# Embedding gathers, bilinear feature-pair products and a three-layer MLP

A Trainium2 kernel in raw Bass, and a series of changes to it. Each change is traced through the code, then its result is given.

The kernel gathers 32 embedding tables on `gpsimd`, transposes each pair of fields on `tensor` into `turned`, and lets `scalar` and `vector` split the result into a rounded high part and a residual low part in the three slots of `stack`. Pair weights arrive in 32 chunks of `w_raw`; `scalar` makes `w_hi`, and `vector` for the first chunks or `gpsimd` for the rest makes `w_lo`. For each of 128 units `tensor` multiplies weights by `stack` into `left`, `vector` multiplies that by the other field in `xt`, and `tensor` sums the products through `selector` into `zsum`. Four blocks of `zsum` plus the dense rows form `z`, which three matmul layers turn into the output. Every queue runs its own static program, and counting semaphores such as `left_done`, `x_lo_done` and `w_lo_dve` order the queues and free the ring slots.

## The inputs

The reference program's inputs, by name, type and shape:

~~~text
dense_ctx: float32 [512, 16]
ids: int32 [512, 32]
tbl_0: float32 [1250, 64]
tbl_1: float32 [12500, 64]
tbl_2: float32 [125000, 64]
tbl_3: float32 [12500, 64]
tbl_4: float32 [1000, 64]
tbl_5: float32 [1250, 64]
tbl_6: float32 [1000, 64]
tbl_7: float32 [1000, 64]
tbl_8: float32 [1250, 64]
tbl_9: float32 [12500, 64]
tbl_10: float32 [12500, 64]
tbl_11: float32 [1250, 64]
tbl_12: float32 [12500, 64]
tbl_13: float32 [125000, 64]
tbl_14: float32 [1000, 64]
tbl_15: float32 [125000, 64]
tbl_16: float32 [1000, 64]
tbl_17: float32 [12500, 64]
tbl_18: float32 [1000, 64]
tbl_19: float32 [12500, 64]
tbl_20: float32 [1000, 64]
tbl_21: float32 [12500, 64]
tbl_22: float32 [1250, 64]
tbl_23: float32 [1250, 64]
tbl_24: float32 [1000, 64]
tbl_25: float32 [1250, 64]
tbl_26: float32 [1000, 64]
tbl_27: float32 [1250, 64]
tbl_28: float32 [1000, 64]
tbl_29: float32 [1250, 64]
tbl_30: float32 [1000, 64]
tbl_31: float32 [1000, 64]
W_top1: float32 [512, 512]
b_top1: float32 [512]
W_top2: float32 [512, 256]
b_top2: float32 [256]
W_top3: float32 [256, 1]
L0_rec_W: float32 [496, 64, 64]
~~~

## The kernel

This version passes the check below.

~~~python
from contextlib import ExitStack
import numpy as np
import concourse.bass as bass
from concourse import mybir
ALU = mybir.AluOpType
ACT = mybir.ActivationFunctionType
F32 = mybir.dt.float32
F32R = mybir.dt.float32r
I32 = mybir.dt.int32
U32 = mybir.dt.uint32
B, F, D = 512, 32, 64
P = 128
DENSE = 16
H1, H2 = 512, 256
BT = B // P
NP = F // 2
BANK = 512
UNITS = []
FIRST = []
for _n in range(NP):
    FIRST.append(len(UNITS))
    UNITS += [(_n, _m) for _m in range(_n)]
    if _n % 2:
        UNITS.append((_n, None))
NU = len(UNITS)
CU = 4
NC = NU // CU
CC = CU * 2 * P
UZ = NU // BT
NZ = NU // UZ
LEFT_BUFS = 3
PROD_BUFS = 4
RAW_BUFS = 3
W_BUFS = 9
STACK_BUFS = 3
ROW_BUFS = 4
DVE_CHUNKS = 12
LEAD_HI = 8
LEAD_LO = 7
LATE = 9
AHEAD = 6
def fields_of(u, half):
    n, m = UNITS[u]
    if m is None:
        k = n - 1 + half
        return 2 * k + 1, (2 * k, None)
    return 2 * n + half, (2 * m, 2 * m + 1)
def pair_index(i, j):
    return i * F - i * (i + 1) // 2 + (j - i - 1)
def z_place(u, half):
    block = 2 * (u % UZ) + half
    return u // UZ, block % 4, block // 4
def transposes_at(n):
    return FIRST[n] if n < LATE else FIRST[n] - AHEAD
def build(nc, a):
    tables = [a[f"tbl_{f}"] for f in range(F)]
    ctx = ExitStack()
    with ctx:
        def sb(name, shape, dt=F32):
            return ctx.enter_context(nc.sbuf_tensor(name, shape, dt))
        def sem(name):
            return ctx.enter_context(nc.semaphore(name))
        ident = sb("ident", [P, P])
        selector = sb("selector", [P, 62])
        ids = sb("ids", [P, BT, F], I32)
        rows = sb("rows", [P, ROW_BUFS, BT, 2, D])
        xt = sb("xt", [P, NP, B])
        stack = sb("stack", [P, STACK_BUFS, 2, B], F32R)
        w_raw = sb("w_raw", [P, RAW_BUFS, CC])
        w_hi = sb("w_hi", [P, W_BUFS, CC], F32R)
        w_lo = sb("w_lo", [P, W_BUFS, CC], F32R)
        prod = sb("prod", [P, PROD_BUFS, 2, B])
        dense = sb("dense", [P, NZ, B])
        z = sb("z", [P, NZ, B])
        w1 = sb("w1", [P, NZ, H1])
        w2 = sb("w2", [P, H1 // P, H2])
        w3 = sb("w3", [P, H2 // P])
        b1 = sb("b1", [P, H1 // P])
        b2 = sb("b2", [P, H2 // P])
        h1 = sb("h1", [P, H1 // P, B])
        h2 = sb("h2", [P, H2 // P, B])
        y = sb("y", [1, B])
        left = ctx.enter_context(nc.psum_tensor("left", [P, LEFT_BUFS, 2, BANK], F32))
        turned = ctx.enter_context(nc.psum_tensor("turned", [P, BANK], F32))
        zsum = ctx.enter_context(nc.psum_tensor("zsum", [P, BANK], F32))
        h1_acc = [left[:, 2, 0, :], left[:, 2, 1, :], left[:, 0, 0, :], left[:, 0, 1, :]]
        h2_acc = [left[:, 1, 0, :], left[:, 1, 1, :]]
        y_acc = turned[0:1, :]
        ids_loaded = sem("ids_loaded")
        raw_loaded = [sem(f"raw_loaded{i}") for i in range(RAW_BUFS)]
        mlp_loaded = sem("mlp_loaded")
        dense_loaded = sem("dense_loaded")
        rows_loaded = [sem(f"rows_loaded{i}") for i in range(ROW_BUFS)]
        y_stored = sem("y_stored")
        ident_zero = sem("ident_zero")
        ident_ready = sem("ident_ready")
        selector_zero = sem("selector_zero")
        selector_ready = sem("selector_ready")
        dense_zero = sem("dense_zero")
        turn_done = sem("turn_done")
        x_hi_done = sem("x_hi_done")
        x_lo_done = sem("x_lo_done")
        w_hi_done = sem("w_hi_done")
        w_lo_dve = sem("w_lo_dve")
        w_lo_pool = sem("w_lo_pool")
        left_done = sem("left_done")
        prod_done = sem("prod_done")
        reduce_done = sem("reduce_done")
        z_done = sem("z_done")
        l1_done = sem("l1_done")
        h1_even = sem("h1_even")
        h1_odd = sem("h1_odd")
        l2_done = sem("l2_done")
        h2_done = sem("h2_done")
        l3_done = sem("l3_done")
        y_done = sem("y_done")
        def wait_w_lo(eng, c):
            if c < DVE_CHUNKS:
                eng.wait_ge(w_lo_dve, c + 1)
            else:
                eng.wait_ge(w_lo_pool, c - DVE_CHUNKS + 1)
        def split_w_lo(eng, c, done):
            eng.wait_ge(w_hi_done, c + 1)
            if c >= W_BUFS:
                eng.wait_ge(left_done, CU * (c - W_BUFS + 1))
            eng.tensor_tensor(w_lo[:, c % W_BUFS, :], w_raw[:, c % RAW_BUFS, :],
                              w_hi[:, c % W_BUFS, :].bitcast(F32), ALU.subtract).then_inc(done, 1)
        block = ctx.enter_context(nc.Block())
        @block.sync
        def _(sp):
            sp.dma_start(ids[:], a["ids"].rearrange("(t p) f -> p t f", p=P)).then_inc(ids_loaded, 16)
            for c in range(NC):
                if c >= RAW_BUFS:
                    wait_w_lo(sp, c - RAW_BUFS)
                for half in range(2):
                    sp.dma_start(w_raw[D * half:D * half + D, c % RAW_BUFS, :],
                                 a["pair_w"][c]).then_inc(raw_loaded[c % RAW_BUFS], 16)
                if c == RAW_BUFS:
                    sp.wait_ge(dense_zero, 1)
                    for k in range(NP):
                        t, g, q = z_place(FIRST[k | 1] + (k | 1), k % 2)
                        r = 32 * g + 2 * q + 1
                        sp.dma_start(dense[r:r + 1, t, :], a["dense_t"][k:k + 1, :]).then_inc(dense_loaded, 16)
                    for dst, name in ((w1, "w_top1"), (w2, "w_top2"), (w3, "w_top3"), (b1, "b_top1"), (b2, "b_top2")):
                        sp.dma_start(dst[:], a[name]).then_inc(mlp_loaded, 16)
            sp.wait_ge(y_done, 1)
            sp.dma_start(a["out"].rearrange("b o -> o b"), y[:]).then_inc(y_stored, 16)
            sp.wait_ge(y_stored, 16)
        @block.gpsimd
        def _(pool):
            pool.memset(ident[:], 0.0).then_inc(ident_zero, 1)
            pool.wait_ge(ident_zero, 1)
            pool.affine_select(out=ident[:], in_=ident[:], compare_op=ALU.not_equal, fill=1.0, base=0,
                               pattern=[[-1, P]], channel_multiplier=1).then_inc(ident_ready, 1)
            pool.wait_ge(ids_loaded, 16)
            def gather(n):
                if n >= ROW_BUFS:
                    pool.wait_ge(turn_done, n - ROW_BUFS + 1)
                for h in range(2):
                    f = 2 * n + h
                    for t in range(BT):
                        pool.indirect_dma_start(
                            out=rows[:, n % ROW_BUFS, t, h, :], out_offset=None, in_=tables[f],
                            in_offset=bass.IndirectOffsetOnAxis(ap=ids[:, t, f:f + 1].bitcast(U32), axis=0),
                        ).then_inc(rows_loaded[n % ROW_BUFS], 16)
            c = DVE_CHUNKS
            for n in range(NP):
                while c < NC and CU * (c - LEAD_LO) + 24 <= FIRST[n]:
                    split_w_lo(pool, c, w_lo_pool)
                    c += 1
                gather(n)
            for c in range(c, NC):
                split_w_lo(pool, c, w_lo_pool)
        @block.scalar
        def _(act):
            def split_w_hi(c):
                act.wait_ge(raw_loaded[c % RAW_BUFS], 32 * (c // RAW_BUFS + 1))
                if c >= W_BUFS:
                    act.wait_ge(left_done, CU * (c - W_BUFS + 1))
                act.activation(w_hi[:, c % W_BUFS, :], w_raw[:, c % RAW_BUFS, :], ACT.Copy).then_inc(w_hi_done, 1)
            def copy_x(n):
                act.wait_ge(turn_done, n + 1)
                if n >= STACK_BUFS:
                    act.wait_ge(left_done, FIRST[n - 1])
                s = n % STACK_BUFS
                act.activation(stack[0:D, s, 0, :], turned[0:D, :], ACT.Copy)
                act.activation(stack[D:P, s, 1, :], turned[D:P, :], ACT.Copy)
                act.activation(xt[:, n, :], turned[:], ACT.Copy).then_inc(x_hi_done, 1)
            c = 0
            for n in range(NP):
                while c < NC and CU * (c - LEAD_HI) <= transposes_at(n):
                    split_w_hi(c)
                    c += 1
                copy_x(n)
            for c in range(c, NC):
                split_w_hi(c)
            act.wait_ge(mlp_loaded, 80)
            for k in (1, 3):
                act.wait_ge(l1_done, k + 1)
                act.activation(h1[:, k, :], h1_acc[k], ACT.Relu, bias=b1[:, k:k + 1]).then_inc(h1_odd, 1)
        @block.vector
        def _(dve):
            dve.memset(selector[:], 0.0).then_inc(selector_zero, 1)
            dve.memset(dense[:], 0.0).then_inc(dense_zero, 1)
            dve.wait_ge(selector_zero, 1)
            dve.memset(selector[0:D, 30:31], 1.0)
            dve.memset(selector[D:P, 31:32], 1.0).then_inc(selector_ready, 1)
            def split_x_lo(n):
                dve.wait_ge(x_hi_done, n + 1)
                s = n % STACK_BUFS
                dve.tensor_tensor(stack[D:P, s, 0, :], xt[0:D, n, :], stack[0:D, s, 0, :].bitcast(F32), ALU.subtract)
                dve.tensor_tensor(stack[0:D, s, 1, :], xt[D:P, n, :], stack[D:P, s, 1, :].bitcast(F32),
                                  ALU.subtract).then_inc(x_lo_done, 1)
            def multiply(u):
                n, m = UNITS[u]
                dve.wait_ge(left_done, u + 1)
                if u >= PROD_BUFS:
                    dve.wait_ge(reduce_done, (u - PROD_BUFS) // 2 + 1)
                other = xt[:, n - 1:n + 1, :] if m is None else xt[:, m:m + 1, :].to_broadcast([P, 2, B])
                dve.tensor_tensor(prod[:, u % PROD_BUFS, :, :], left[:, u % LEFT_BUFS, :, :], other,
                                  ALU.mult).then_inc(prod_done, 1)
            def copy_z(t):
                if t == 0:
                    dve.wait_ge(dense_loaded, 16 * NP)
                dve.wait_ge(reduce_done, UZ // 2 * (t + 1))
                dve.tensor_tensor(z[:, t, :], zsum[:], dense[:, t, :], ALU.add).then_inc(z_done, 1)
            c = 0
            n = 0
            for u in range(NU):
                while c < DVE_CHUNKS and CU * (c - LEAD_LO) <= u:
                    split_w_lo(dve, c, w_lo_dve)
                    c += 1
                while n < NP and transposes_at(n) <= u:
                    split_x_lo(n)
                    n += 1
                multiply(u)
                if u % UZ == 3 and u > UZ:
                    copy_z(u // UZ - 1)
            copy_z(NZ - 1)
            dve.wait_ge(mlp_loaded, 80)
            for k in (0, 2):
                dve.wait_ge(l1_done, k + 1)
                dve.tensor_scalar(h1[:, k, :], h1_acc[k], b1[:, k:k + 1], 0.0, ALU.add, ALU.max).then_inc(h1_even, 1)
            for k in range(H2 // P):
                dve.wait_ge(l2_done, k + 1)
                dve.tensor_scalar(h2[:, k, :], h2_acc[k], b2[:, k:k + 1], 0.0, ALU.add, ALU.max).then_inc(h2_done, 1)
            dve.wait_ge(l3_done, 1)
            dve.tensor_copy(y[:], y_acc).then_inc(y_done, 1)
        @block.tensor
        def _(pe):
            def transpose_x(n):
                pe.wait_ge(rows_loaded[n % ROW_BUFS], 16 * 2 * BT * (n // ROW_BUFS + 1))
                if n == 0:
                    pe.wait_ge(ident_ready, 1)
                else:
                    pe.wait_ge(x_hi_done, n)
                for t in range(BT):
                    mm = pe.transpose(turned[:, P * t:P * t + P],
                                      rows[:, n % ROW_BUFS, t, :, :].rearrange("p h d -> p (h d)"), ident[:])
                mm.then_inc(turn_done, 1)
            def left_products(u):
                n, m = UNITS[u]
                c = u // CU
                if u % CU == 0:
                    pe.wait_ge(w_hi_done, c + 1)
                    wait_w_lo(pe, c)
                if u == FIRST[n]:
                    pe.wait_ge(x_lo_done, n + 1)
                if u >= LEFT_BUFS:
                    pe.wait_ge(prod_done, u - LEFT_BUFS + 1)
                for half in range(2):
                    j, _ = fields_of(u, half)
                    moving = stack[:, (j // 2) % STACK_BUFS, j % 2, :]
                    col = P * (2 * (u % CU) + half)
                    out = left[:, u % LEFT_BUFS, half, :]
                    pe.matmul(out, w_hi[:, c % W_BUFS, col:col + P], moving, start=True, stop=False)
                    mm = pe.matmul(out, w_lo[:, c % W_BUFS, col:col + P], moving, start=False, stop=True)
                mm.then_inc(left_done, 1)
            def reduce(pair):
                pe.wait_ge(prod_done, 2 * pair + 2)
                t = 2 * pair // UZ
                if 2 * pair % UZ == 0 and t:
                    pe.wait_ge(z_done, t)
                for u in (2 * pair, 2 * pair + 1):
                    for half in range(2):
                        _, g, q = z_place(u, half)
                        mm = pe.matmul(zsum[32 * g:32 * g + 32, :], selector[:, 30 - 2 * q:62 - 2 * q],
                                       prod[:, u % PROD_BUFS, half, :], start=(q == 0), stop=(q == 15),
                                       tile_position=(0, 32 * g))
                mm.then_inc(reduce_done, 1)
            def layer1(k, tiles, last=False):
                for t in tiles:
                    mm = pe.matmul(h1_acc[k], w1[:, t, P * k:P * k + P], z[:, t, :],
                                   start=(t == 0), stop=(t == NZ - 1))
                if last:
                    mm.then_inc(l1_done, 1)
            n = 0
            for u in range(NU):
                while n < NP and transposes_at(n) <= u:
                    transpose_x(n)
                    n += 1
                if u == 0:
                    pe.wait_ge(selector_ready, 1)
                left_products(u)
                if u % 2 and u > 1:
                    reduce(u // 2 - 1)
            pe.wait_ge(mlp_loaded, 80)
            pe.wait_ge(z_done, NZ - 1)
            pe.wait_ge(prod_done, NU - 2)
            layer1(0, range(NZ - 1))
            layer1(1, range(NZ - 1))
            reduce(NU // 2 - 1)
            layer1(2, range(NZ - 1))
            layer1(3, range(NZ - 1))
            pe.wait_ge(z_done, NZ)
            for k in range(H1 // P):
                layer1(k, [NZ - 1], last=True)
            for o in range(H2 // P):
                for k in range(H1 // P):
                    if o == 0:
                        pe.wait_ge(h1_odd if k % 2 else h1_even, k // 2 + 1)
                    mm = pe.matmul(h2_acc[o], w2[:, k, P * o:P * o + P], h1[:, k, :],
                                   start=(k == 0), stop=(k == H1 // P - 1))
                mm.then_inc(l2_done, 1)
            for k in range(H2 // P):
                pe.wait_ge(h2_done, k + 1)
                mm = pe.matmul(y_acc, w3[:, k:k + 1], h2[:, k, :], start=(k == 0), stop=(k == H2 // P - 1))
            mm.then_inc(l3_done, 1)
def kernel(**inputs):
    import concourse.bacc as bacc
    from concourse.bass_utils import run_bass_kernel_spmd
    w = np.asarray(inputs["L0_rec_W"])
    order = [pair_index(i, fields_of(u, half)[0]) if i is not None else len(w)
             for u in range(NU) for half in range(2) for i in fields_of(u, half)[1]]
    padded = np.concatenate([w.transpose(0, 2, 1), np.zeros((1, D, D), w.dtype)])
    pair_w = padded[np.array(order)].reshape(NC, 4 * CU, D, D).transpose(0, 2, 1, 3).reshape(NC, D, CC)
    w_top1 = np.asarray(inputs["W_top1"])
    row_of = np.zeros((P, NZ), np.int64)
    for u in range(NU):
        for half in range(2):
            t, g, q = z_place(u, half)
            j, outs = fields_of(u, half)
            for o, i in enumerate(outs):
                row_of[32 * g + 2 * q + o, t] = len(w) + j // 2 if i is None else pair_index(i, j)
    arrays = {f"tbl_{f}": np.asarray(inputs[f"tbl_{f}"]) for f in range(F)}
    arrays["ids"] = np.asarray(inputs["ids"])
    arrays["pair_w"] = pair_w
    arrays["dense_t"] = np.asarray(inputs["dense_ctx"]).T
    arrays["w_top1"] = w_top1[row_of]
    arrays["w_top2"] = np.asarray(inputs["W_top2"]).reshape(H1 // P, P, H2).transpose(1, 0, 2)
    arrays["w_top3"] = np.asarray(inputs["W_top3"]).reshape(H2 // P, P).T
    arrays["b_top1"] = np.asarray(inputs["b_top1"]).reshape(H1 // P, P).T
    arrays["b_top2"] = np.asarray(inputs["b_top2"]).reshape(H2 // P, P).T
    arrays = {k: np.ascontiguousarray(v) for k, v in arrays.items()}
    nc = bacc.Bacc("TRN2", target_bir_lowering=False, num_devices=1)
    aps = {k: nc.dram_tensor(f"{k}_dram", v.shape, mybir.dt.from_np(v.dtype), kind="ExternalInput").ap()
           for k, v in arrays.items()}
    aps["out"] = nc.dram_tensor("out_dram", (B, 1), F32, kind="ExternalOutput").ap()
    build(nc, aps)
    arrays = {f"{k}_dram": v for k, v in arrays.items()}
    return run_bass_kernel_spmd(nc, [arrays], core_ids=[0]).results[0]["out_dram"]
~~~

## The check

Each version is built for the chip and then run in the instruction-level simulator with its race detector on. The run must end, and the outputs must be finite and agree with the reference within bounds. A version can fail by a data race (a PSUM bank conflict among them), a semaphore race, a deadlock, NaN or inf, wrong values, a read of memory that it has not written, or a refusal by the build. The simulator fills memory that was never written with NaN and refuses most reads of bytes that still belong to an earlier tile.

## Change 1, to the kernel above

~~~diff
--- before.py
+++ after.py
@@ -265,7 +265,7 @@
                     pe.wait_ge(w_hi_done, c + 1)
                     wait_w_lo(pe, c)
                 if u == FIRST[n]:
-                    pe.wait_ge(x_lo_done, n + 1)
+                    pe.wait_ge(x_lo_done, 2 * (n + 1))
                 if u >= LEFT_BUFS:
                     pe.wait_ge(prod_done, u - LEFT_BUFS + 1)
                 for half in range(2):
~~~

At the first unit of each pair `n`, `left_products` now waits for `x_lo_done` to reach `2 * (n + 1)` instead of `n + 1`. Two things are to be checked: whether `split_x_lo` raises `x_lo_done` to each awaited count before `vector` blocks in a `multiply` that needs those products, and whether both low halves of the `stack` slot are written before `left_products` reads them.

`split_x_lo` puts `.then_inc(x_lo_done, 1)` on its second subtraction only, so each pair adds one. `FIRST[0]` and `FIRST[1]` are both 0, so at `u` = 0 the `vector` queue runs `split_x_lo(0)` and `split_x_lo(1)`, and the count stands at 2. `UNITS[0]` is `(1, 0)`, so `left_products(0)` has `n` = 1 and waits for 2 * (1 + 1) = 4. The third and fourth increments belong to `split_x_lo(2)` and `split_x_lo(3)`, which the loop issues at `u` = 2 and `u` = 4.

In front of those stands `multiply(0)` with `dve.wait_ge(left_done, u + 1)`, a wait for 1. Only the last matmul of `left_products(0)` raises `left_done` to 1, and `tensor` is held before the first. `tensor` lacks `x_lo_done` 4 from `vector`, and `vector` lacks `left_done` 1 from `tensor`.

Unit 0 reads `stack` slot 1, whose two low halves `split_x_lo(1)` has already produced. The data is there, but the count stays at 2 and neither queue moves again.

Verdict: it deadlocks.

Result: the version deadlocked.

~~~text
DeadlockException: Deadlock detected!
simulate(): machine quiescent with 33 timeline(s) still parked — deadlock:
  core 0 I-106: parked on SemWait { wait: SyncWait { sync_type: semaphore, id: 120, ant_name: Some("w_lo_dve"), wait_mode: sem_ge_imm, wait_value: Some(9), wait_reg: None }, receive_overhead_ns: 0 }
  core 0 I-1306: parked on DeviceAcquire { device: Engine { engine: PE, component: WAIT_STAGE }, role: OTHER, parts: DeviceParts { mask: 65535, mode: 0 } }
  core 0 I-1306: parked on SemWait { wait: SyncWait { sync_type: semaphore, id: 118, ant_name: Some("x_lo_done"), wait_mode: sem_ge_imm, wait_value: Some(4), wait_reg: None }, receive_overhead_ns: 29 }
  core 0 I-1307: parked on DeviceAcquire { device: Engine { engine: PE, component: WAIT_STAGE }, role: OTHER, parts: DeviceParts { mask: 65535, mode: 0 } }
[cut]
~~~

## Change 2, to the kernel above

~~~diff
--- before.py
+++ after.py
@@ -34,11 +34,15 @@
 W_BUFS = 9
 STACK_BUFS = 3
 ROW_BUFS = 4
-DVE_CHUNKS = 12
+DVE_CHUNKS = 15
 LEAD_HI = 8
+LEAD_HI_LATE = 3
 LEAD_LO = 7
-LATE = 9
-AHEAD = 6
+AHEAD = [0, 0, 0, 0, 1, 1, 4] + 9 * [6]
+TURN_UNITS = 2
+POOL_W = 1
+POOL_X = 11
+MLP_LOAD = 10
 def fields_of(u, half):
     n, m = UNITS[u]
     if m is None:
@@ -51,7 +55,12 @@
     block = 2 * (u % UZ) + half
     return u // UZ, block % 4, block // 4
 def transposes_at(n):
-    return FIRST[n] if n < LATE else FIRST[n] - AHEAD
+    return FIRST[n] - AHEAD[n]
+def x_lo_at(x):
+    n, h = x // 2, x % 2
+    return min(transposes_at(n) + TURN_UNITS + h, FIRST[n])
+def chunks_by(n, lead):
+    return min(4 * (n + 1), lead + 1 + transposes_at(n) // CU, NC)
 def build(nc, a):
     tables = [a[f"tbl_{f}"] for f in range(F)]
     ctx = ExitStack()
@@ -135,7 +144,7 @@
                 for half in range(2):
                     sp.dma_start(w_raw[D * half:D * half + D, c % RAW_BUFS, :],
                                  a["pair_w"][c]).then_inc(raw_loaded[c % RAW_BUFS], 16)
-                if c == RAW_BUFS:
+                if c == MLP_LOAD:
                     sp.wait_ge(dense_zero, 1)
                     for k in range(NP):
                         t, g, q = z_place(FIRST[k | 1] + (k | 1), k % 2)
@@ -165,7 +174,7 @@
                         ).then_inc(rows_loaded[n % ROW_BUFS], 16)
             c = DVE_CHUNKS
             for n in range(NP):
-                while c < NC and CU * (c - LEAD_LO) + 24 <= FIRST[n]:
+                while c < NC and CU * c - POOL_W < FIRST[n] - POOL_X:
                     split_w_lo(pool, c, w_lo_pool)
                     c += 1
                 gather(n)
@@ -188,7 +197,7 @@
                 act.activation(xt[:, n, :], turned[:], ACT.Copy).then_inc(x_hi_done, 1)
             c = 0
             for n in range(NP):
-                while c < NC and CU * (c - LEAD_HI) <= transposes_at(n):
+                while c < chunks_by(n, LEAD_HI if c < DVE_CHUNKS else LEAD_HI_LATE):
                     split_w_hi(c)
                     c += 1
                 copy_x(n)
@@ -205,11 +214,11 @@
             dve.wait_ge(selector_zero, 1)
             dve.memset(selector[0:D, 30:31], 1.0)
             dve.memset(selector[D:P, 31:32], 1.0).then_inc(selector_ready, 1)
-            def split_x_lo(n):
+            def split_x_lo(n, h):
                 dve.wait_ge(x_hi_done, n + 1)
                 s = n % STACK_BUFS
-                dve.tensor_tensor(stack[D:P, s, 0, :], xt[0:D, n, :], stack[0:D, s, 0, :].bitcast(F32), ALU.subtract)
-                dve.tensor_tensor(stack[0:D, s, 1, :], xt[D:P, n, :], stack[D:P, s, 1, :].bitcast(F32),
+                own, free = (slice(0, D), slice(D, P)) if h == 0 else (slice(D, P), slice(0, D))
+                dve.tensor_tensor(stack[free, s, h, :], xt[own, n, :], stack[own, s, h, :].bitcast(F32),
                                   ALU.subtract).then_inc(x_lo_done, 1)
             def multiply(u):
                 n, m = UNITS[u]
@@ -225,16 +234,16 @@
                 dve.wait_ge(reduce_done, UZ // 2 * (t + 1))
                 dve.tensor_tensor(z[:, t, :], zsum[:], dense[:, t, :], ALU.add).then_inc(z_done, 1)
             c = 0
-            n = 0
+            x = 0
             for u in range(NU):
-                while c < DVE_CHUNKS and CU * (c - LEAD_LO) <= u:
-                    split_w_lo(dve, c, w_lo_dve)
-                    c += 1
-                while n < NP and transposes_at(n) <= u:
-                    split_x_lo(n)
-                    n += 1
+                while x < F and x_lo_at(x) <= u:
+                    while c < min(chunks_by(x // 2, LEAD_LO), DVE_CHUNKS):
+                        split_w_lo(dve, c, w_lo_dve)
+                        c += 1
+                    split_x_lo(x // 2, x % 2)
+                    x += 1
                 multiply(u)
-                if u % UZ == 3 and u > UZ:
+                if u % UZ == 1 and u > UZ:
                     copy_z(u // UZ - 1)
             copy_z(NZ - 1)
             dve.wait_ge(mlp_loaded, 80)
@@ -265,7 +274,7 @@
                     pe.wait_ge(w_hi_done, c + 1)
                     wait_w_lo(pe, c)
                 if u == FIRST[n]:
-                    pe.wait_ge(x_lo_done, n + 1)
+                    pe.wait_ge(x_lo_done, 2 * (n + 1))
                 if u >= LEFT_BUFS:
                     pe.wait_ge(prod_done, u - LEFT_BUFS + 1)
                 for half in range(2):
~~~

The change signals each half of `split_x_lo` separately and reschedules the transposes, the weight splits on three engines, the dense and MLP loads and `copy_z`. Two things are to be checked: whether every wait in `split_w_hi`, `split_w_lo`, `gather` and `copy_x` is met by work queued ahead of it, and whether `x_lo_done` at `2 * (n + 1)` covers both halves of the `stack` slot.

Ahead of `copy_x(n)`, `chunks_by` admits chunks up to 8 + `transposes_at(n) // CU`, so the slot wait `CU * (c - W_BUFS + 1)` never exceeds `transposes_at(n)`, units that `tensor` issues before `transpose_x(n)`. The `4 * (n + 1)` term admits four chunks before `copy_x(0)` and eight before `copy_x(1)`; chunk 7's refill follows `vector`'s split of chunk 4, which has no `x_hi_done` wait above 1 in front of it. Later `vector` splits that refills follow precede a lower pair's `split_x_lo`.

`gpsimd` splits chunk 15 before `gather(12)`, 16–18 before `gather(13)`, 19–21 before `gather(14)` and 22–25 before `gather(15)`; `scalar` converts each batch ahead of `copy_x(n - 1)`. The refills in front of `copy_x(12)` to `copy_x(15)` need splits up to 16, 19, 23 and 26, queued behind no gather later than that pair's own. The slot waits of the four Pool batches end at `left_done` 28, 40, 52 and 68, units of lower pairs whose weights are split earlier. Where they wait, `gather(n)` needs `turn_done` n - 3, raised by `transpose_x(n - 4)`, and `copy_x(n)` needs `left_done` `FIRST[n - 1]`, which is at most `transposes_at(n)`.

`x_lo_at` is capped at `FIRST[n]`, so both halves precede `multiply(FIRST[n])`. Each adds one, in order of `x`. The Trainium skill's "PSUM — Partial Sum Buffer" calls the VectorE queue strict FIFO, so 2 * (n + 1) covers halves 0 to 2n + 1.

Verdict: it passes the check.

Result: the version passed the check.

## Change 3, on top of change 2

~~~diff
--- before.py
+++ after.py
@@ -34,14 +34,13 @@
 W_BUFS = 9
 STACK_BUFS = 3
 ROW_BUFS = 4
-DVE_CHUNKS = 15
+DVE_CHUNKS = 12
 LEAD_HI = 8
-LEAD_HI_LATE = 3
 LEAD_LO = 7
-AHEAD = [0, 0, 0, 0, 1, 1, 4] + 9 * [6]
-TURN_UNITS = 2
-POOL_W = 1
-POOL_X = 11
+LATE = 9
+AHEAD = 6
+POOL_W = 16
+POOL_X = 20
 MLP_LOAD = 10
 def fields_of(u, half):
     n, m = UNITS[u]
@@ -55,10 +54,7 @@
     block = 2 * (u % UZ) + half
     return u // UZ, block % 4, block // 4
 def transposes_at(n):
-    return FIRST[n] - AHEAD[n]
-def x_lo_at(x):
-    n, h = x // 2, x % 2
-    return min(transposes_at(n) + TURN_UNITS + h, FIRST[n])
+    return FIRST[n] if n < LATE else FIRST[n] - AHEAD
 def chunks_by(n, lead):
     return min(4 * (n + 1), lead + 1 + transposes_at(n) // CU, NC)
 def build(nc, a):
@@ -197,7 +193,7 @@
                 act.activation(xt[:, n, :], turned[:], ACT.Copy).then_inc(x_hi_done, 1)
             c = 0
             for n in range(NP):
-                while c < chunks_by(n, LEAD_HI if c < DVE_CHUNKS else LEAD_HI_LATE):
+                while c < chunks_by(n, LEAD_HI):
                     split_w_hi(c)
                     c += 1
                 copy_x(n)
@@ -236,14 +232,14 @@
             c = 0
             x = 0
             for u in range(NU):
-                while x < F and x_lo_at(x) <= u:
+                while x < F and transposes_at(x // 2) + (x % 2 and x // 2 >= LATE) <= u:
                     while c < min(chunks_by(x // 2, LEAD_LO), DVE_CHUNKS):
                         split_w_lo(dve, c, w_lo_dve)
                         c += 1
                     split_x_lo(x // 2, x % 2)
                     x += 1
                 multiply(u)
-                if u % UZ == 1 and u > UZ:
+                if u % UZ == 3 and u > UZ:
                     copy_z(u // UZ - 1)
             copy_z(NZ - 1)
             dve.wait_ge(mlp_loaded, 80)
~~~

The change restores the earlier transpose schedule, twelve `vector` chunks and the earlier `copy_z` point, uses one `LEAD_HI` throughout, and moves the Pool splits. Two things are to be checked: whether each `w_raw` refill that `split_w_hi` awaits before `copy_x` depends only on `w_lo_pool` splits reachable without that copy, and whether both increments of `x_lo_done` for pair `n` are issued before `multiply(FIRST[n])`.

`chunks_by` gives `scalar` chunks 15–16 before `copy_x(8)`, 17–19 before `copy_x(10)`, 20–21 before `copy_x(11)`, 22–24 before `copy_x(12)`, 25–27 before `copy_x(13)` and 28–31 before `copy_x(14)`. A refill of chunk `c` waits for split `c - 3`, so these copies need splits up to 13, 16, 18, 21, 24 and 28. `gpsimd` queues those behind gathers 10, 11, 12, 13, 14 and 15, which wait for `turn_done` 7 to 12. Each count is reached by transposes of lower pairs than the copy in question. Split `c - 3` also needs its own conversion, earlier on `scalar`, and a `left_done` count 12 below chunk `c`'s slot wait, which is at most `transposes_at(n)`. Chunks 3–14 refill after `vector`'s splits 0–11, which stand behind no `split_x_lo` but those of lower pairs. No refill needs the copy behind it.

For `n` below 9 both halves are issued at `u` = `FIRST[n]`; from 9 on they fall at `FIRST[n]` - 6 and - 5. The `while` loop stands before `multiply(u)`, so 2 * (n + 1) increments precede `multiply(FIRST[n])`. Their `x_hi_done` comes through `transpose_x(n)`, which `tensor` issues at `transposes_at(n)`, ahead of every left product of pair `n`.

Verdict: it passes the check.

Result: the version passed the check.

## Change 4, on top of change 2

~~~diff
--- before.py
+++ after.py
@@ -174,7 +174,7 @@
                         ).then_inc(rows_loaded[n % ROW_BUFS], 16)
             c = DVE_CHUNKS
             for n in range(NP):
-                while c < NC and CU * c - POOL_W < FIRST[n] - POOL_X:
+                while c < NC and CU * (c - LEAD_LO) + 24 <= FIRST[n]:
                     split_w_lo(pool, c, w_lo_pool)
                     c += 1
                 gather(n)
~~~

The Pool queue now places its `split_w_lo` calls among the gathers by `CU * (c - LEAD_LO) + 24 <= FIRST[n]`. Two things are to be checked: whether `w_hi_done` for each chunk split before `gather(n)` can be reached without the rows that gather loads, and whether the `left_done` count that frees each `w_lo` slot can be reached without those rows.

The condition reduces to 4c - 4 <= `FIRST[n]`. With `FIRST` at 60, 72, 84, 98 and 112, `gpsimd` splits 15–16 before `gather(11)`, 17–19 before `gather(12)`, 20–22 before `gather(13)`, 23–25 before `gather(14)` and 26–29 before `gather(15)`. `scalar` converts 15–16 before `copy_x(11)`, 17–19 before `copy_x(12)`, 20–22 before `copy_x(13)`, 23–26 before `copy_x(14)` and 27–29 before `copy_x(15)`. Each conversion therefore stands ahead of `copy_x(n)` and behind no copy later than `copy_x(n - 1)`. Its refill needs split `c - 3`: `vector`'s 12–14 for chunks 15–17, then Pool splits queued earlier, down to 26 for chunk 29. None of this uses the rows of pair `n`.

The slot wait is `CU * (c - W_BUFS + 1)`, which for the last chunk of each batch is 32, 44, 56, 68 and 84. `tensor` issues `transpose_x(11)` to `transpose_x(15)` at units 54, 66, 78, 92 and 106, after those units, and the units belong to lower pairs. Their chunks reach at most 7, 10, 13, 16 and 20, all split before the batch that waits. The slots free without the pending gather.

Verdict: it passes the check.

Result: the version passed the check.

## Change 5, on top of change 2

~~~diff
--- before.py
+++ after.py
@@ -197,7 +197,7 @@
                 act.activation(xt[:, n, :], turned[:], ACT.Copy).then_inc(x_hi_done, 1)
             c = 0
             for n in range(NP):
-                while c < chunks_by(n, LEAD_HI if c < DVE_CHUNKS else LEAD_HI_LATE):
+                while c < NC and CU * (c - LEAD_HI) <= transposes_at(n):
                     split_w_hi(c)
                     c += 1
                 copy_x(n)
~~~

The scalar queue now issues `split_w_hi` ahead of each `copy_x(n)` by `CU * (c - LEAD_HI) <= transposes_at(n)` instead of `chunks_by`. Two things are to be checked: whether the `w_raw` refills needed before `copy_x(0)` depend only on `w_lo_dve` splits that `vector` issues before waiting on `x_hi_done`, and whether later `w_hi` slots are freed by `left_done` counts reachable before the next `copy_x`.

With `LEAD_HI` 8 and `transposes_at(0)` 0, the loop admits `c` up to 8, so nine `split_w_hi` calls stand ahead of `copy_x(0)`. Chunk 7 is the third load of `w_raw` slot 1 and waits for `raw_loaded[1]` at 96. `sync` issues that load only after `wait_w_lo(sp, c - RAW_BUFS)` for chunk 4, which is `w_lo_dve` at 5. On `vector`, `chunks_by(0, LEAD_LO)` is min(4, 8, 32) = 4, so splits 0–3 are followed by `split_x_lo(0, 0)`, which waits for `x_hi_done` 1. The split of chunk 4 stands behind it.

The first `x_hi_done` comes from `copy_x(0)`, queued behind chunks 7 and 8. So `scalar` waits for `sync`, `sync` for `vector`, and `vector` for `scalar`, with `raw_loaded[1]` at 64, `w_lo_dve` at 4 and `x_hi_done` at 0.

The first slot wait is chunk 9's, for `left_done` 4, ahead of `copy_x(3)`. The new bound keeps `CU * (c - 8)` within `transposes_at(n)`, units queued before `transpose_x(n)`, so slots close no circle. The queues stop earlier, at chunk 7.

Verdict: it deadlocks.

Result: the version deadlocked.

~~~text
DeadlockException: Deadlock detected!
simulate(): machine quiescent with 36 timeline(s) still parked — deadlock:
  core 0 I-1314: parked on DeviceAcquire { device: Engine { engine: PE, component: WAIT_STAGE }, role: OTHER, parts: DeviceParts { mask: 65535, mode: 0 } }
  core 0 I-1314: parked on SemWait { wait: SyncWait { sync_type: semaphore, id: 117, ant_name: Some("x_hi_done"), wait_mode: sem_ge_imm, wait_value: Some(1), wait_reg: None }, receive_overhead_ns: 29 }
  core 0 I-1315: parked on DeviceAcquire { device: Engine { engine: PE, component: WAIT_STAGE }, role: OTHER, parts: DeviceParts { mask: 65535, mode: 0 } }
  core 0 I-1316: parked on DeviceAcquire { device: Engine { engine: PE, component: WAIT_STAGE }, role: OTHER, parts: DeviceParts { mask: 65535, mode: 0 } }
[cut]
~~~
